# A change to a kernel

A Trainium2 kernel in raw Bass. Each change is traced through the code before it is run; then its result is given, and at the end why.

## The inputs

The reference program's inputs, by name, type and shape:

~~~text
L0_attn_x: float32 [32, 256, 128]
L0_attn_W_in: float32 [512, 128]
L0_attn_conv_w: float32 [256, 1, 4]
L0_attn_conv_b: float32 [256]
L0_attn_W_x: float32 [288, 256]
L0_attn_W_dt: float32 [256, 256]
L0_attn_b_dt: float32 [256]
L0_attn_A_log: float32 [256, 16]
L0_attn_D: float32 [256]
L0_attn_W_out: float32 [128, 256]
L0_ffn_w_gate: float32 [128, 8]
L0_ffn_w1: float32 [8, 128, 256]
L0_ffn_w3: float32 [8, 128, 256]
L0_ffn_w2: float32 [8, 256, 128]
~~~

## The kernel

This version passes the check below. Parts that the changes do not touch are left out, as marked.

~~~python
import concourse.bass as bass
from concourse import mybir
from contextlib import ExitStack
F32 = mybir.dt.float32
F32R = mybir.dt.float32r
I32 = mybir.dt.int32
U32 = mybir.dt.uint32
ALU = mybir.AluOpType
ACT = mybir.ActivationFunctionType
AX_X = mybir.AxisListType.X
P = 128
BATCH, SEQ, D = 32, 256, 128
TOKENS = BATCH * SEQ
TILES = TOKENS // P
GROUP = 512
GROUPS = TOKENS // GROUP
GT = GROUP // P
SPG = GROUP // SEQ
INNER, STATE, TAPS = 256, 16, 4
HALVES = INNER // P
EXPERTS, HID, TOP_K = 8, 256, 2
SLOTS = 512
PAIRS = TOKENS * TOP_K
SUB = SLOTS // 2
FULL = PAIRS // SLOTS - 1
MIXED = EXPERTS // 2
MOE_TILES = FULL + MIXED + 1
HALF = MOE_TILES - 1
ENTRIES = FULL + 2 * MIXED + 1
BINS = 2 * EXPERTS
STEPS_T = TOKENS // SUB
NONE = 1000.0
EPS = 1e-5
QUARTERS = 4
FILLED = 16 * 2 * GT
QT = TILES // QUARTERS
OWN, SHARE, HOME = D, D + 2, D + 4
ROW = D + 5
STEPS_A = 12
EXP_CAP = 40.0
SLOT3 = 3
REGION = TOKENS + SLOTS
CHUNKS = ((0, 1), (1, 3))
CHOICES = ((0, 1), (1, 2), (3, 1))
ROWS_V = (13,)
ROWS_P = (1, 3, 5, 6, 9, 11, 14)
ROWS_A = tuple(g for g in range(GROUPS) if g not in ROWS_V + ROWS_P)
BLOCK = 2 * GT
BLOCKS = TILES // BLOCK
STORED = (STEPS_A - 2) // 2
SUMS = ((6, 7), (0, 1, 2, 3, 4, 5))
EARLY = (6, 7)
STORES = (5, 6)
OUTS = 8
CHAIN = 7
TABLES_AT = 78
def block_kernel(nc, x, W_in, conv_w, conv_b, W_x, W_dt, b_dt, A_log, D_skip, W_out,
                 w_gate, w1, w3, w2, out):
    xs_dram = nc.dram_tensor("moe_in", (EXPERTS * REGION, ROW), F32, kind="Internal").ap()
    yt_dram = nc.dram_tensor("moe_out", (PAIRS, D), F32, kind="Internal").ap()
    ctx = ExitStack()
    with ctx:
        def sb(name, shape, dt=F32):
            return ctx.enter_context(nc.sbuf_tensor(name, shape, dt))
        def pb(name):
            return ctx.enter_context(nc.psum_tensor(name, [P, 2 * GROUP], F32))
        def sem(name):
            return ctx.enter_context(nc.semaphore(name))
        xacc = sb("xacc", [P, TILES, D])
        xnT = sb("xnT", [P, TOKENS])
        xn = sb("xn", [P, TILES * ROW])
        xn_row = xn[:, :].rearrange("p (t r) -> p t r", r=ROW)
        WinT = sb("WinT", [P, 2 * INNER])
        Wc = sb("Wc", [P, HALVES, INNER])
        WgB = sb("WgB", [P, 4, P])
        WoT = sb("WoT", [P, HALVES, D])
        cw = sb("cw", [P, HALVES, TAPS])
        cb = sb("cb", [P, HALVES])
        bdt = sb("bdt", [P, HALVES])
        dsk = sb("dsk", [P, HALVES])
        dsk8 = sb("dsk8", [P, HALVES])
        wg = sb("wg", [P, EXPERTS])
        ident = sb("ident", [P, P])
        slot_u = sb("slot_u", [P, TOP_K, TILES], U32)
        eid_i = sb("eid_i", [P, ENTRIES], I32)
        src_i = sb("src_i", [P, ENTRIES], I32)
        dst_u = sb("dst_u", [P, MOE_TILES, GT], U32)
        pad_i = sb("pad_i", [P, EXPERTS], I32)
        nbdt = sb("nbdt", [P, HALVES])
# ... lines 90 to 96 left out
        acc = sb("acc", [P, HALVES, GROUP])
        xc = sb("xc", [P, SLOT3, HALVES, GROUP])
        sz = sb("sz", [P, SLOT3, HALVES, GROUP])
        ebuf = sb("ebuf", [P, HALVES, GROUP])
        th = sb("th", [P, HALVES, GROUP])
        al = sb("al", [P, HALVES, GROUP])
        gbuf = sb("gbuf", [P, HALVES, GROUP])
        hbuf = sb("hbuf", [P, HALVES, GROUP])
        Wtap = sb("Wtap", [P, TAPS, P])
        y2 = sb("y2", [P, HALVES, GROUP])
        thg = sb("thg", [P, SLOT3, 2, GROUP])
        whi = sb("whi", [P, 2, 2 * HID], F32R)
        wlo = sb("wlo", [P, 2, 2 * HID], F32R)
        whix = sb("whix", [P, 2 * HID], F32R)
        wlox = sb("wlox", [P, 2 * HID], F32R)
        xhi = sb("xhi", [P, 2, SLOTS], F32R)
        xlo = sb("xlo", [P, 2, SLOTS], F32R)
        def in_xn(at, n):
            return xn[:, at:at + n]
        spent = OUTS * GROUP
        w13 = [xnT[:, spent + 512 * b:spent + 512 * (b + 1)] for b in range(2)]
# ... lines 118 to 124 left out
        def flat(t):
            return t.rearrange("p a b -> p (a b)")
# ... lines 127 to 161 left out
        def je(t):
            return t.rearrange("p (j e) -> p j e", e=EXPERTS)
        L = je(hbuf[:, 0, :])
# ... lines 165 to 181 left out
        PA, PB, PC, PD = pb("PA"), pb("PB"), pb("PC"), pb("PD")
# ... lines 183 to 221 left out
        s_u = sem("s_u")
        s_g = sem("s_g")
        s_abs = sem("s_abs")
        s_exp = sem("s_exp")
        s_ln = sem("s_ln")
        s_dt = sem("s_dt")
        s_th = sem("s_th")
        s_al = sem("s_al")
        s_thg = sem("s_thg")
        s_ch = sem("s_ch")
        s_y2 = sem("s_y2")
        s_out = sem("s_out")
        s_add = sem("s_add")
        s_w13 = [sem(f"s_w13_{b}") for b in range(2)]
        s_w2 = [sem(f"s_w2_{b}") for b in range(2)]
        s_xs = [sem(f"s_xs_{b}") for b in range(2)]
        s_ys = [sem(f"s_ys_{b}") for b in range(OUTS)]
        s_w13x = [sem(f"s_w13x_{m}") for m in range(MIXED)]
        s_w2x = [sem(f"s_w2x_{m}") for m in range(MIXED)]
# ... lines 241 to 252 left out
        s_yc = sem("s_yc")
# ... lines 254 to 267 left out
            def whole(g):
                step(g, g % SLOT3, g + 1 < GROUPS, 0 <= g < GROUPS, 1 <= g <= GROUPS, g >= 2)
# ... lines 270 to 279 left out
        def logits_at(q):
            return (q + 1) % 2 * 512 + q // 2 * 256
        def rows_v(quarters):
            return sum(g < quarters * QT // GT for g in ROWS_V)
        def rows_a(quarters):
            return sum(g < quarters * QT // GT for g in ROWS_A)
        def rows_p(quarters):
            return sum(g < quarters * QT // GT for g in ROWS_P)
        def choices(n):
            return sum(q0 < CHUNKS[n][0] + CHUNKS[n][1] for q0, _ in CHOICES)
        def rows_at(t, n):
            if isinstance(t, int):
                return sum(32 if FULL <= u < HALF else 16 for u in range(t % 2, t + 1, 2))
            return n * 16 + 16
        def slots(t):
            return SUB if isinstance(t, int) and t == HALF else SLOTS
        def halves(ap, t):
            n = slots(t)
            return ap if n == SLOTS else ap.rearrange("p (c s) -> p c s", c=HALVES)[:, :, 0:n]
        def is_mixed(t):
            return isinstance(t, int) and FULL <= t < HALF
        @block.sync
        def _(sp):
# ... lines 303 to 320 left out
            def entry(table, t, last):
                at = slice(t, t + 1) if isinstance(t, int) else bass.ds(t, 1)
                return sp.value_load(table[0:1, at], min_val=0, max_val=last)
            def load_weights(t, b):
                e = entry(eid_i, t, EXPERTS - 1)
                sp.wait_ge(s_whi, t - 1)
                sp.wait_ge(s_wlo, t - 1)
                dst = w13[b].rearrange("p (a h) -> p a h", a=2)
                sp.dma_start(dst[:, 0, :], w1[bass.ds(e, 1)].rearrange("e d h -> d (e h)")).then_inc(s_w13[b], 16)
                sp.dma_start(dst[:, 1, :], w3[bass.ds(e, 1)].rearrange("e d h -> d (e h)")).then_inc(s_w13[b], 16)
            def load_rows(t, b):
                row = entry(src_i, t, EXPERTS * REGION - SLOTS)
                sp.wait_ge(s_T, t - 1)
                sp.wait_ge(s_part, t - 1)
                sp.wait_ge(s_dst, t - 1)
                sp.dma_start(xs[b],
                             xs_dram[bass.ds(row, SLOTS), :].rearrange("(j p) d -> p j d", p=P)).then_inc(s_xs[b], 16)
            def load_up_last(t, b):
                at = FULL + 2 * (t - FULL) if t >= FULL else t
                e = entry(eid_i, at, EXPERTS - 1)
                sp.wait_ge(s_whi, t - 1)
                sp.wait_ge(s_wlo, t - 1)
                dst = w13[b].rearrange("p (a h) -> p a h", a=2)
                sp.dma_start(dst[:, 0, :], w1[bass.ds(e, 1)].rearrange("e d h -> d (e h)")).then_inc(s_w13[b], 16)
                sp.dma_start(dst[:, 1, :], w3[bass.ds(e, 1)].rearrange("e d h -> d (e h)")).then_inc(s_w13[b], 16)
                parts = 2 if is_mixed(t) else 1
                n = slots(t) // parts
                for h in range(parts):
                    row = entry(src_i, at + h, EXPERTS * REGION - SLOTS)
                    if h == 0:
                        sp.wait_ge(s_T, t - 1)
                        sp.wait_ge(s_part, t - 1)
                        sp.wait_ge(s_dst, t - 1)
                    sp.dma_start(xs[b][:, h * (n // P):(h + 1) * (n // P), :],
                                 xs_dram[bass.ds(row, n), :].rearrange("(j p) d -> p j d", p=P)).then_inc(s_xs[b], 16)
                return e
            def load_down_last(t, b, e):
                sp.wait_ge(s_y, t - 1)
                sp.dma_start(w2b[b].rearrange("p (o k d) -> p o k d", o=1, k=HALVES),
                             w2[bass.ds(e, 1)].rearrange("e (k p) d -> p e k d", p=P)).then_inc(s_w2[b], 16)
            def load_down(t, b):
                e = entry(eid_i, t, EXPERTS - 1)
                sp.wait_ge(s_y, t - 1)
                sp.dma_start(w2b[b].rearrange("p (o k d) -> p o k d", o=1, k=HALVES),
                             w2[bass.ds(e, 1)].rearrange("e (k p) d -> p e k d", p=P)).then_inc(s_w2[b], 16)
            sp.wait_ge(s_eid, 1)
            sp.wait_ge(s_zrow, 1)
            for e in range(EXPERTS):
                row = entry(pad_i, e, EXPERTS * REGION - SLOTS)
                sp.dma_start(xs_dram[bass.ds(row, SLOTS), :].rearrange("(j p) d -> p j d", p=P),
                             zrow[:, :, :].broadcast_to([P, GT, ROW])).then_inc(s_fill, 16)
            sp.wait_ge(s_fill, 16 * EXPERTS)
            def store_base(k):
                sp.wait_ge(s_add, 2 * k + 3)
                at = slice(k * BLOCK, (k + 1) * BLOCK)
                sp.dma_start(out_t[:, at], xacc[:, at]).then_inc(s_base, 16)
            for k in range(STORED - 1):
                store_base(k)
            sp.wait_ge(s_xp, 12)
            sp.wait_ge(s_z, 12)
            first = []
            for t in range(2):
                e = entry(eid_i, t, EXPERTS - 1)
                first.append(entry(src_i, t, EXPERTS * REGION - SLOTS))
                dst = w13[t].rearrange("p (a h) -> p a h", a=2)
                sp.dma_start(dst[:, 0, :], w1[bass.ds(e, 1)].rearrange("e d h -> d (e h)")).then_inc(s_w13[t], 16)
                sp.dma_start(dst[:, 1, :], w3[bass.ds(e, 1)].rearrange("e d h -> d (e h)")).then_inc(s_w13[t], 16)
# ... lines 388 to 403 left out
                load_rows(i * 2 + 5, 1)
            t = 2 + (FULL - 4) // 2 * 2
            load_down(t, t % 2)
            held = {t + 2: load_up_last(t + 2, t % 2)}
            load_down(t + 1, (t + 1) % 2)
            for t in range(t + 2, MOE_TILES):
                if t + 1 < MOE_TILES:
                    held[t + 1] = load_up_last(t + 1, (t + 1) % 2)
                load_down_last(t, t % 2, held[t])
            for k in STORES:
                sp.wait_ge(s_got[k], 16 * TOP_K)
                sp.wait_ge(s_add, 2 * k + 3)
                at = slice(k * BLOCK, (k + 1) * BLOCK)
                sp.dma_start(out_t[:, at], xacc[:, at]).then_inc(s_store, 16)
            last = ((TILES - BLOCK, GT), (TILES - GT, 2), (TILES - 2, 2))
            sp.wait_ge(s_got[BLOCKS - 1], 16 * TOP_K)
            for n, (j, jn) in enumerate(last):
                sp.wait_ge(s_add, GROUPS + n)
                sp.dma_start(out_t[:, j:j + jn], xacc[:, j:j + jn]).then_inc(s_store, 16)
            sp.wait_ge(s_store, 16 * (len(STORES) + len(last)))
        @block.gpsimd
        def _(gp):
# ... lines 426 to 437 left out
            gp.iota(iot[:, 136 + STORED * BLOCK:136 + TILES], [[TOP_K * P * BLOCK, BLOCKS - STORED], [1, BLOCK]],
                    base=STORED * TOP_K * P * BLOCK, channel_multiplier=BLOCK).then_inc(s_cst, 1)
            gp.iota(iot[:, 200:201], [[0, 1]], base=PAIRS, channel_multiplier=1).then_inc(s_cst, 1)
            gp.wait_ge(s_cst, 13)
# ... lines 442 to 454 left out
            def normalise(g):
                q = g * GT // QT
                gp.wait_ge(s_shift, q + 1)
                for t in range(g * GT, (g + 1) * GT):
                    at = slice(t - q * QT, t - q * QT + 1)
                    last = gp.tensor_scalar(xn_row[:, t, 0:D], xacc[:, t, :], rstd[:, q, at], shift[:, q, at],
                                            ALU.mult, ALU.add)
                last.then_inc(s_xnp, 1)
# ... lines 463 to 468 left out
            def follow(i):
# ... lines 470 to 481 left out
                elif i >= 39:
                    gp.wait_ge(s_ch, min(1 + (i - 39) * CHAIN // 9, (STEPS_A - 2) * CHAIN))
            for n, (q0, qn) in enumerate(CHUNKS):
                gp.wait_ge(s_slot, n + 1)
# ... lines 486 to 495 left out
            for t in range(MOE_TILES):
                gp.wait_ge(s_dst, t + 1)
                gp.wait_ge(s_yc, t + 1)
                for j in range(slots(t) // P):
                    if j == 1:
                        gp.wait_ge(s_h1, min(t + 3, MOE_TILES))
                    elif j == 2:
                        gp.wait_ge(s_h3, min(t + 3, MOE_TILES))
                    elif j == 3:
                        gp.wait_ge(s_T, min(t + 4, MOE_TILES))
                    gp.indirect_dma_start(yt_dram, bass.IndirectOffsetOnAxis(ap=dst_u[:, t, j:j + 1], axis=0),
                                          yo[t % OUTS][:, j, :], None, bounds_check=PAIRS - 1, oob_is_err=False).then_inc(s_ys[t % OUTS], 16)
            for b in range(OUTS):
                gp.wait_ge(s_ys[b], 16 * sum(slots(t) // P for t in range(b, MOE_TILES, OUTS)))
            gp.wait_ge(s_base, 16 * STORED)
            for some in SUMS:
                for c in range(TOP_K):
# ... lines 513 to 523 left out
        def _(pe):
# ... lines 525 to 555 left out
            def logits(g):
                pe.wait_ge(s_xnT, g + 1)
                q = g * GT // QT
                if q >= 2:
                    pe.wait_ge(s_lcp, q - 1)
                for j in range(GT * g, GT * g + GT):
                    at = logits_at(q) + (j - q * QT) * EXPERTS
                    last = pe.matmul(PC[:, at:at + P], xnT[:, j * P:(j + 1) * P],
                                     wg[:, :].unsqueeze(1).broadcast_to([P, P // EXPERTS, EXPERTS]),
                                     start=True, stop=True)
                last.then_inc(s_lg, 1)
            def ranks(n):
                q0, qn = CHUNKS[n]
                pe.wait_ge(s_msk, choices(n))
                m = msk[:, q0 * QT:(q0 + qn) * QT, :].rearrange("p j e -> p (j e)")
                at, to = q0 * QT * EXPERTS, (q0 + qn) * QT * EXPERTS
                pe.matmul(PD[:, at:to], tri, m, start=True, stop=True).then_inc(s_rk, 1)
                pe.matmul(PD[:, 512 + at:512 + to], ones_pp, m, start=True, stop=True).then_inc(s_rk, 1)
            def gates(g, slot, b):
                static = isinstance(g, int)
                if not (static and g < 1):
                    pe.wait_ge(s_thg, g)
                else:
                    pe.wait_ge(s_slot, len(CHUNKS))
                for n in range(2):
                    for k in range(HALVES):
                        last = pe.matmul(PD[:, n * GROUP:(n + 1) * GROUP], WgB[:, n * 2 + k, :],
                                         xc[:, slot, k, :], start=(k == 0), stop=(k == 1))
                last.then_inc(s_g, 1)
            def out(g, slot, b):
                static = isinstance(g, int)
                pe.wait_ge(s_y2, g - 1)
                if b:
                    pe.wait_ge(s_sz, g + 1)
                else:
                    pe.wait_ge(s_add, g - 1)
                for j in range(GT):
                    for k in range(HALVES):
                        last = pe.matmul(PB[:, j * D:(j + 1) * D], y2[:, k, j * P:(j + 1) * P], WoT[:, k, :],
                                         start=(k == 0), stop=(k == 1))
                last.then_inc(s_out, 1)
            def project(g, slot, b):
                static = isinstance(g, int)
                pe.wait_ge(s_xc, g + 1)
                if not (static and g < 1):
                    pe.wait_ge(s_dt, g)
                else:
                    pe.wait_ge(s_lcp, QUARTERS)
                for c_ in range(HALVES):
                    for k in range(HALVES):
                        last = pe.matmul(PC[:, c_ * GROUP:(c_ + 1) * GROUP], Wc[:, k, c_ * P:(c_ + 1) * P],
                                         xc[:, slot, k, :], start=(k == 0), stop=(k == 1))
                last.then_inc(s_u, 1)
            def source(g, at=0, n=GROUP):
                return xnT[:, bass.ds(g * GROUP + (GROUP + at), n)] if not isinstance(g, int) else \
                    xnT[:, (g + 1) * GROUP + at:(g + 1) * GROUP + at + n]
            def convolved(g):
                pe.matmul(PA[:, GROUP:2 * GROUP], WinT[:, P:2 * P], source(g), start=True, stop=True).then_inc(s_xr, 1)
                pe.matmul(PA[:, SEQ:GROUP], WinT[:, 0:P], source(g, SEQ, SEQ), start=True, stop=True)
                for j in range(TAPS):
                    last = pe.matmul(PA[:, j:SEQ], Wtap[:, TAPS - 1 - j, :], source(g, 0, SEQ - j),
                                     start=(j == 0), stop=(j == TAPS - 1))
                last.then_inc(s_xp, 1)
            def gated(g):
                for c_ in range(HALVES):
                    last = pe.matmul(PB[:, c_ * GROUP:(c_ + 1) * GROUP],
                                     WinT[:, INNER + c_ * P:INNER + (c_ + 1) * P], source(g), start=True, stop=True)
                last.then_inc(s_z, 1)
            def mix(g, slot, a, b, c, d):
                static = isinstance(g, int)
                if a and not (static and g == STEPS_A):
                    if not (static and g + 1 < 1):
                        pe.wait_ge(s_taps, g + 1)
                    if static and g == 0:
                        pe.wait_ge(s_xc, 1)
                    convolved(g)
                if d:
                    out(g, slot, b)
                if b:
                    project(g, slot, b)
                if a:
                    if not (static and g + 1 < 1):
                        pe.wait_ge(s_sz, g + 1)
                    if d:
                        pe.wait_ge(s_add, g)
                    gated(g)
                if b:
                    if static and g == STEPS_A:
                        pe.wait_ge(s_yc, MOE_TILES)
                    gates(g, slot, b)
            def rows(g, between=None):
                if g in ROWS_P:
                    pe.wait_ge(s_xnp, ROWS_P.index(g) + 1)
                elif g in ROWS_V:
                    pe.wait_ge(s_xn, ROWS_V.index(g) + 1)
                else:
                    pe.wait_ge(s_xna, ROWS_A.index(g) + 1)
                if g >= 2:
                    pe.wait_ge(s_xnT, g - 1)
                for j in range(GT):
                    t = g * GT + j
                    at = (g % 2) * 512 + j * P
                    last = pe.transpose(PA[:, at:at + P], xn_row[:, t, 0:D], ident[:, :])
                last.then_inc(s_xt, 1)
                if between:
                    between()
                if g * GT % QT:
                    logits(g - 1)
                if (g + 1) * GT % QT == 0:
                    logits(g)
# ... lines 666 to 674 left out
            for g in range(11, GROUPS):
                rows(g)
            pe.wait_ge(s_xnT, GROUPS)
            pe.wait_ge(s_wcp, 3)
            convolved(-1)
# ... lines 680 to 686 left out
            def transp(t, n, b, first):
                pe.wait_ge(s_xs[b], rows_at(t, n))
                if not first:
                    pe.wait_ge(s_xhi, t)
                    pe.wait_ge(s_xlo, t)
                for j in range(slots(t) // P):
                    last = pe.transpose(PD[:, j * P:(j + 1) * P], xs[b][:, j, 0:D], ident[:, :])
                last.then_inc(s_T, 1)
            def up(t, b, first):
                pe.wait_ge(s_wlo, t + 1)
                pe.wait_ge(s_xhi, t + 1)
                for m, (ps, free, done) in enumerate(((PA, s_sil, s_h1), (PB, s_hid, s_h3))):
                    if not first:
                        pe.wait_ge(free, t)
                    elif m == 0:
                        pe.wait_ge(s_taps, STEPS_A + 1)
                    else:
                        pe.wait_ge(s_sz, STEPS_A + 1)
                        pe.wait_ge(s_add, STEPS_A - 1)
                    out_c = [ps[:, c_ * SLOTS:(c_ + 1) * SLOTS] for c_ in range(HALVES)]
                    w_c = [slice(m * HID + c_ * P, m * HID + (c_ + 1) * P) for c_ in range(HALVES)]
                    for o, at in zip(out_c, w_c):
                        pe.matmul(o, whi[:, b, at], xhi[:, b, :], start=True, stop=False)
                        pe.matmul(o, wlo[:, b, at], xhi[:, b, :], start=False, stop=False)
                    pe.wait_ge(s_xlo, t + 1)
                    for o, at in zip(out_c, w_c):
                        last = pe.matmul(o, whi[:, b, at], xlo[:, b, :], start=False, stop=True)
                    last.then_inc(done, 1)
# ... lines 715 to 733 left out
            def down(t, n, b, first):
# ... lines 735 to 739 left out
                if not first:
                    pe.wait_ge(s_yc, t)
                for j in range(slots(t) // P):
                    for k in range(HALVES):
                        last = pe.matmul(PD[:, 512 + j * D:512 + (j + 1) * D],
                                         hid[b][:, k * SLOTS + j * P:k * SLOTS + (j + 1) * P],
                                         (w2x[t - FULL] if mixed and j >= GT // 2 else w2b[b])[:, k * D:(k + 1) * D],
                                         start=(k == 0), stop=(k == 1))
                last.then_inc(s_y, 1)
            pe.wait_ge(s_thg, STEPS_A)
            transp(0, 0, 0, True)
            up(0, 0, True)
            transp(1, 0, 1, False)
            up(1, 1, False)
            transp(2, 1, 0, False)
            down(0, 0, 0, True)
            with pe.Fori(0, (FULL - 4) // 2) as i:
                up(i * 2 + 2, 0, False)
                transp(i * 2 + 3, i + 1, 1, False)
# ... lines 759 to 762 left out
            for t in range(2 + (FULL - 4) // 2 * 2, MOE_TILES):
# ... lines 764 to 769 left out
                down(t - 1, (t - 1) // 2, (t - 1) % 2, False)
            pe.wait_ge(s_sil, MOE_TILES)
            convolved(STEPS_A)
            t = MOE_TILES - 1
            down(t, t // 2, t % 2, False)
            pe.wait_ge(s_hid, MOE_TILES)
            mixer(pe, mix, STEPS_A, GROUPS - 1)
            g = GROUPS - 1
# ... lines 778 to 780 left out
            out(g + 1, (g + 1) % SLOT3, False)
            pe.wait_ge(s_add, GROUPS)
            for h in range(2):
                pe.wait_ge(s_y2, GROUPS + h)
                for j in range(2 * h, 2 * h + 2):
                    at = h * GROUP + j * D
# ... lines 787 to 791 left out
        def _(act):
            act.preload_act_table_set("natural_log_exp_and_others")
            def setup(r):
                act.wait_ge(s_wtp, (0, 3, 1, 2).index(r) + 1)
                if r == 0:
                    act.activation(WinT[:, :], PB[:, 0:512], ACT.Copy).then_inc(s_wcp, 1)
                    act.activation(wdtT, PB[:, 512:1024].rearrange("p (a b) -> p a b", a=2), ACT.Copy).then_inc(s_wcp, 1)
                elif r == 3:
                    act.activation(Wtap[:, :, :], PB[:, 0:512].rearrange("p (a b) -> p a b", a=TAPS),
                                   ACT.Copy).then_inc(s_wcp, 1)
                elif r == 1:
                    act.activation(WoT[:, :, :], PB[:, 0:256].rearrange("p (a b) -> p a b", a=2), ACT.Copy,
                                   scale=-0.125).then_inc(s_wcp, 1)
                    act.activation(WgB[:, :, :], PB[:, 512:1024].rearrange("p (a b) -> p a b", a=4),
                                   ACT.Copy).then_inc(s_wcp, 1)
                else:
                    act.activation(Wc[:, :, :], PB[:, 0:512].rearrange("p (a b) -> p a b", a=2),
                                   ACT.Copy).then_inc(s_wcp, 1)
                    act.activation(dsk8[:, :], dsk[:, :], ACT.Copy, scale=-8.0).then_inc(s_wcp, 1)
                    act.activation(nbdt[:, :], bdt[:, :], ACT.Copy, scale=-1.0).then_inc(s_wcp, 1)
                    act.activation(bdt05[:, :], bdt[:, :], ACT.Copy, scale=0.05).then_inc(s_wcp, 1)
            def softmax_exp(n):
                q0, qn = CHUNKS[n]
                J = slice(q0 * QT, (q0 + qn) * QT)
                act.wait_ge(s_dlt, choices(n))
                act.activation(den[:, J], dlt[:, J], ACT.Exp).then_inc(s_edl, 1)
            def normalise(g):
                q = g * GT // QT
                act.wait_ge(s_shift, q + 1)
                for t in range(g * GT, (g + 1) * GT):
                    at = slice(t - q * QT, t - q * QT + 1)
                    last = act.activation(xn_row[:, t, 0:D], xacc[:, t, :], ACT.Identity,
                                          bias=shift[:, q, at], scale=rstd[:, q, at])
                last.then_inc(s_xna, 1)
            def root(q):
                act.wait_ge(s_var, q + 1)
                act.activation(lnv[:, q], var[:, q], ACT.Ln).then_inc(s_lnv, 1)
                act.wait_ge(s_lnv, q + 1)
                act.activation(rst[:, q], lnv[:, q], ACT.Exp, scale=-0.5).then_inc(s_std, 1)
            def take(g):
                act.wait_ge(s_xt, g + 1)
                act.activation(xnT[:, g * GROUP:(g + 1) * GROUP], PA[:, (g % 2) * 512:(g % 2) * 512 + 512],
                               ACT.Copy).then_inc(s_xnT, 1)
# ... lines 835 to 868 left out
            act.activation(acc[:, 0, SEQ:GROUP], PA[:, SEQ:GROUP], ACT.Identity,
                           bias=cb[:, 0:1], scale=cw[:, 0, TAPS - 1:TAPS]).then_inc(s_tap0, 1)
            setup(1)
            softmax_exp(1)
# ... lines 873 to 878 left out
            act.wait_ge(s_z, 1)
            act.activation(sz[:, 0].rearrange("p a b -> p (a b)"), PB[:, :], ACT.Silu).then_inc(s_sz, 1)
            def mix(g, slot, a, b, c, d, held=False):
                static = isinstance(g, int)
                nxt = (slot + 1) % SLOT3
                def conv():
                    act.wait_ge(s_xr, g + 2)
                    if not (static and g + 1 < 1):
                        act.wait_ge(s_xc, g + 1)
                    act.activation(acc[:, 1, :], PA[:, GROUP:2 * GROUP], ACT.Identity,
                                   bias=cb[:, 1:2], scale=cw[:, 1, TAPS - 1:TAPS])
                    act.wait_ge(s_xp, g + 2)
                    if not (static and g < 2):
                        act.wait_ge(s_ch, g * CHAIN - CHAIN)
                    act.activation(xc[:, nxt, 0, 0:SEQ], PA[:, 0:SEQ], ACT.Silu, bias=cb[:, 0:1])
                    act.activation(acc[:, 0, SEQ:GROUP], PA[:, SEQ:GROUP], ACT.Identity,
                                   bias=cb[:, 0:1], scale=cw[:, 0, TAPS - 1:TAPS]).then_inc(s_tap0, 1)
                def decay():
                    act.wait_ge(s_dt, g)
                    if not (static and g < 2):
                        act.wait_ge(s_ch, g * CHAIN - 2 * CHAIN + 1)
                    for c_ in range(HALVES):
                        last = act.activation(th[:, c_, :], ebuf[:, c_, :], ACT.Tanh, scale=0.05,
                                              bias=bdt05[:, c_:c_ + 1])
                    last.then_inc(s_th, 1)
                    act.wait_ge(s_th, g)
                    if not (static and g < 2):
                        act.wait_ge(s_ch, g * CHAIN - 2 * CHAIN + 5)
                    act.activation(al[:, :, :], th[:, :, :], ACT.Copy, bias=0.5, scale=0.5).then_inc(s_al, 1)
                if c and static and g == STEPS_A:
                    decay()
# ... lines 910 to 913 left out
                if b:
                    act.preload_act_table_set("natural_log_exp_and_others")
                    act.wait_ge(s_u, g + 1)
                    if not (static and g < 1):
                        act.wait_ge(s_th, g)
                    for c_ in range(HALVES):
                        last = act.activation(ebuf[:, c_, :], PC[:, c_ * GROUP:(c_ + 1) * GROUP], ACT.Abs,
                                              bias=bdt[:, c_:c_ + 1])
                    last.then_inc(s_abs, 1)
                    act.wait_ge(s_abs, g + 1)
                    act.activation(ebuf[:, :, :], ebuf[:, :, :], ACT.Exp, scale=-1.0).then_inc(s_exp, 1)
                    act.wait_ge(s_exp, g + 1)
                    act.activation(ebuf[:, :, :], ebuf[:, :, :], ACT.Ln, bias=1.0).then_inc(s_ln, 1)
                    act.preload_act_table_set("silu_and_others")
                if a and not held:
                    act.wait_ge(s_z, g + 2)
                    act.activation(sz[:, nxt].rearrange("p a b -> p (a b)"), PB[:, :], ACT.Silu).then_inc(s_sz, 1)
                if b:
                    act.wait_ge(s_g, g + 1)
                    act.activation(thg[:, slot].rearrange("p a b -> p (a b)"), PD[:, :], ACT.Tanh,
                                   scale=0.5).then_inc(s_thg, 1)
                if a and not held:
                    act.wait_ge(s_taps, g + 2)
                    act.activation(xc[:, nxt].rearrange("p a b -> p (a b)")[:, SEQ:2 * GROUP], flat(acc[:, :, :])[:, SEQ:2 * GROUP],
                                   ACT.Silu).then_inc(s_xc, 1)
            mixer(act, mix, 0, 1)
            act.wait_ge(s_tab, 1)
            mixer(act, mix, 1, STEPS_A - 1)
            def round_w(t, n, b, first):
                act.wait_ge(s_w13[b], n * 32 + 32)
                if not first:
                    act.wait_ge(s_h3, t - 1)
                act.activation(whi[:, b, :], w13[b], ACT.Copy).then_inc(s_whi, 1)
            def round_mixed(t, b):
                m = t - FULL
                act.wait_ge(s_w13x[m], 32)
                if m:
                    act.wait_ge(s_h3, t)
                act.activation(whix[:, :], w13x[m], ACT.Copy).then_inc(s_whix, 1)
            def second(m):
                return act.value_load(eid_i[0:1, FULL + 2 * m + 1:FULL + 2 * m + 2], min_val=0, max_val=EXPERTS - 1)
            def load_second_up(m):
                e = second(m)
                dst = w13x[m].rearrange("p (a h) -> p a h", a=2)
                act.dma_start(dst[:, 0, :], w1[bass.ds(e, 1)].rearrange("e d h -> d (e h)")).then_inc(s_w13x[m], 16)
                act.dma_start(dst[:, 1, :], w3[bass.ds(e, 1)].rearrange("e d h -> d (e h)")).then_inc(s_w13x[m], 16)
            def load_second_down(m):
                e = second(m)
                act.dma_start(w2x[m].rearrange("p (o k d) -> p o k d", o=1, k=HALVES),
                              w2[bass.ds(e, 1)].rearrange("e (k p) d -> p e k d", p=P)).then_inc(s_w2x[m], 16)
            def round_x(t, b):
                act.wait_ge(s_T, t + 1)
                act.activation(xhi[:, b, 0:slots(t)], PD[:, 0:slots(t)], ACT.Copy).then_inc(s_xhi, 1)
            def gate(t, first):
                act.wait_ge(s_h1, t + 1)
                if not first:
                    act.wait_ge(s_hid, t)
                act.activation(halves(sil, t), halves(PA[:, :], t), ACT.Silu).then_inc(s_sil, 1)
            def tile_step(t, n, b, more):
                if more:
                    round_w(t + 1, n + b, 1 - b, False)
                gate(t, False)
                if more and isinstance(t, int) and is_mixed(t + 1):
                    round_mixed(t + 1, 1 - b)
                if more:
                    round_x(t + 1, 1 - b)
# ... lines 980 to 983 left out
            act.wait_ge(s_z, held + 2)
            act.activation(sz[:, STEPS_A % SLOT3].rearrange("p a b -> p (a b)"), PB[:, :], ACT.Silu).then_inc(s_sz, 1)
            round_w(1, 0, 1, True)
            act.wait_ge(s_taps, held + 2)
# ... lines 988 to 1010 left out
        def _(ve):
            count = [0]
            def link(ins):
                count[0] += 1
                ins.then_inc(s_dve, 1)
                ve.wait_ge(s_dve, count[0])
            ve.sem_inc(s_add, 1)
            def spread(q, j0, j1):
                if j0 == 0:
                    ve.wait_ge(s_x[q] if q else s_x0, 16)
                for j in range(j0, j1):
                    if q == 0 and j == QT // 2:
                        ve.wait_ge(s_x[q], 16)
                    last = ve.bn_stats(st[:, j, :], xacc[:, q * QT + j, :])
                link(last)
            def variance(q):
                for j in range(QT):
                    last = ve.bn_aggr(mv[:, q, j, :], st[:, j, :])
                link(last)
                ve.tensor_scalar(var[:, q], mv[:, q, :, 1], EPS, None, ALU.add).then_inc(s_var, 1)
                ve.wait_ge(s_var, q + 1)
            def factors(q):
                ve.wait_ge(s_std, q + 1)
                link(ve.tensor_tensor(nrt, var[:, q], rst[:, q], ALU.mult))
                link(ve.scalar_tensor_tensor(nrt, nrt, -0.5, rst[:, q], ALU.mult, ALU.mult))
                link(ve.scalar_tensor_tensor(rstd[:, q], nrt, 1.5, rst[:, q], ALU.add, ALU.mult))
                ve.scalar_tensor_tensor(shift[:, q], mv[:, q, :, 0], -1.0, rstd[:, q],
                                        ALU.mult, ALU.mult).then_inc(s_shift, 1)
            def scale(g):
                q = g * GT // QT
                ve.wait_ge(s_shift, q + 1)
                for t in range(g * GT, (g + 1) * GT):
                    at = slice(t - q * QT, t - q * QT + 1)
                    last = ve.tensor_scalar(xn_row[:, t, 0:D], xacc[:, t, :], rstd[:, q, at], shift[:, q, at],
                                            ALU.mult, ALU.add)
                last.then_inc(s_xn, 1)
            def pick(logit, best, oh, t_, c_, shape):
                rev_b = rev.unsqueeze(1).broadcast_to(shape)
                link(ve.reduce_max(best, logit, AX_X))
                link(ve.tensor_tensor(t_, logit, best.unsqueeze(2).broadcast_to(shape), ALU.is_equal))
                link(ve.tensor_tensor(t_, t_, rev_b, ALU.mult))
                link(ve.reduce_max(c_, t_, AX_X))
                link(ve.tensor_tensor(oh, rev_b, c_.unsqueeze(2).broadcast_to(shape), ALU.is_equal))
            def take_logits(q):
                ve.wait_ge(s_lg, (q + 1) * QT // GT)
                at, Q = logits_at(q), slice(q * QT, (q + 1) * QT)
                ve.tensor_copy(L[:, Q, :], je(PC[:, at:at + QT * EXPERTS])).then_inc(s_lcp, 1)
            def chunk(n):
                q0, qn = CHUNKS[n]
                return q0 * QT, qn * QT, slice(q0 * QT, (q0 + qn) * QT)
            def choose(n):
                q0, qn = CHOICES[n]
                j0, jn, J = q0 * QT, qn * QT, slice(q0 * QT, (q0 + qn) * QT)
                shape = [P, jn, EXPERTS]
                ve.wait_ge(s_lcp, (j0 + jn) // QT)
                pick(L[:, J, :], m1[:, J], oh1[:, J, :], tmp[:, J, :], xn_row[:, J, OWN], shape)
                link(ve.scalar_tensor_tensor(L2[:, J, :], oh1[:, J, :], -3.0e38, L[:, J, :], ALU.mult, ALU.add))
                pick(L2[:, J, :], m2[:, J], oh2[:, J, :], tmp[:, J, :], xn_row[:, J, OWN + 1], shape)
                ve.tensor_tensor(msk[:, J, :], oh1[:, J, :], oh2[:, J, :], ALU.add).then_inc(s_msk, 1)
                ve.tensor_tensor(dlt[:, J], m2[:, J], m1[:, J], ALU.subtract).then_inc(s_dlt, 1)
# ... lines 1071 to 1090 left out
            def chain(g, slot, part):
                prv = (slot + 2) % SLOT3
                gates = thg[:, prv]
                def step(ins):
                    ins.then_inc(s_ch, 1)
                def after(n):
                    ve.wait_ge(s_ch, g * CHAIN - CHAIN + n)
                if part == 0:
                    ve.wait_ge(s_th, g)
                    step(ve.scalar_tensor_tensor(gbuf[:, :, :], th[:, :, :], -1.0, xc[:, prv], ALU.add, ALU.mult))
                    ve.wait_ge(s_al, g)
                    step(ve.tensor_scalar(al[:, :, :], al[:, :, :], 0.01, 0.99, ALU.max, ALU.min))
                elif part == 1:
                    after(2)
                    step(ve.memset(al[:, :, :].rearrange("p a (s l) -> p a s l", s=SPG)[:, :, :, 0], 0.0))
                    ve.wait_ge(s_thg, g)
                    step(ve.scalar_tensor_tensor(gbuf[:, :, :], gates[:, 0:1, :].broadcast_to([P, HALVES, GROUP]), 1.0,
                                                 gbuf[:, :, :], ALU.add, ALU.mult))
                elif part == 2:
                    after(4)
                    for c_ in range(HALVES):
                        last = ve.tensor_tensor_scan(hbuf[:, c_, :], al[:, c_, :], gbuf[:, c_, :], 0.0, ALU.mult, ALU.add)
                    step(last)
                elif part == 3:
                    after(5)
                    step(ve.scalar_tensor_tensor(hbuf[:, :, :], gates[:, 1:2, :].broadcast_to([P, HALVES, GROUP]), 1.0,
                                                 hbuf[:, :, :], ALU.add, ALU.mult))
                else:
# ... lines 1119 to 1131 left out
            def softplus(g):
                ve.wait_ge(s_ln, g + 1)
                for c_ in range(HALVES):
                    last = ve.scalar_tensor_tensor(ebuf[:, c_, :], PC[:, c_ * GROUP:(c_ + 1) * GROUP],
                                                   nbdt[:, c_:c_ + 1], ebuf[:, c_, :], ALU.max, ALU.add)
                last.then_inc(s_dt, 1)
# ... lines 1138 to 1150 left out
            def add_out(g):
                static = isinstance(g, int)
                ve.wait_ge(s_out, g)
                if static and (g - 2) // 2 in EARLY:
                    ve.wait_ge(s_got[(g - 2) // 2], 16 * TOP_K)
                at = bass.ds(g * GT - 2 * GT, GT) if not static else slice((g - 2) * GT, (g - 1) * GT)
                ve.tensor_tensor(xacc[:, at, :], PB[:, 0:GROUP].rearrange("p (j d) -> p j d", j=GT),
                                 xacc[:, at, :], ALU.add).then_inc(s_add, 1)
# ... lines 1159 to 1180 left out
            def mix_before_experts(g, slot, a, b, c, d):
                tap(g, 1, 0)
                tap(g, 1, 1)
                add_out(g)
                chain(g, slot, 0)
                for j in (2, 3):
                    tap(g, j, 0)
                    tap(g, j, 1)
                softplus(g)
            H = QT // 2
# ... lines 1191 to 1259 left out
            def low(t, b, first):
                ve.wait_ge(s_xhi, t + 1)
                if not first:
                    ve.wait_ge(s_h3, t - 1)
                ve.tensor_tensor(xlo[:, b, 0:slots(t)], PD[:, 0:slots(t)], xhi[:, b, 0:slots(t)].bitcast(F32), ALU.subtract).then_inc(s_xlo, 1)
            def glu(t, b, first):
                ve.wait_ge(s_h3, t + 1)
                ve.wait_ge(s_sil, t + 1)
                if not first:
                    ve.wait_ge(s_y, t - 1)
                ve.tensor_tensor(halves(hid[b], t), halves(sil, t), halves(PB[:, :], t), ALU.mult).then_inc(s_hid, 1)
            def low_w(t, b, first):
                ve.wait_ge(s_whi, t + 1)
                if not first:
                    ve.wait_ge(s_h3, t - 1)
                ve.tensor_tensor(wlo[:, b, :], w13[b], whi[:, b, :].bitcast(F32), ALU.subtract).then_inc(s_wlo, 1)
            def tile_at(t):
                return slice(t, t + 1) if isinstance(t, int) else bass.ds(t, 1)
            def low_mixed(t, b):
                ve.wait_ge(s_whix, t - FULL + 1)
                if t > FULL:
                    ve.wait_ge(s_h3, t)
                ve.tensor_tensor(wlox[:, :], w13x[t - FULL], whix[:, :].bitcast(F32), ALU.subtract).then_inc(s_wlox, 1)
            def match(t, n, b, first):
# ... lines 1284 to 1287 left out
                if is_mixed(t):
                    at = FULL + 2 * (t - FULL)
                    for h in range(2):
                        J = slice(h * (GT // 2), (h + 1) * (GT // 2))
# ... lines 1292 to 1301 left out
            def share(t, b, first):
                ve.wait_ge(s_mine, t + 1)
                if not first:
                    ve.wait_ge(s_ps, t)
                n = slots(t) // P
                ve.tensor_tensor(part[:, 0:n, :], mine[:, 0:n, :], xs[b][:, 0:n, SHARE:SHARE + TOP_K],
                                 ALU.mult).then_inc(s_part, 1)
                ve.scalar_tensor_tensor(dst_u[:, tile_at(t), 0:n], mine[:, 0:n, 1].unsqueeze(1), float(P * BLOCK),
                                        xs[b][:, 0:n, HOME].unsqueeze(1), ALU.mult, ALU.add).then_inc(s_dst, 1)
            def sum_p(t, b, first):
                ve.wait_ge(s_part, t + 1)
                if not first:
                    ve.wait_ge(s_yc, t - 1)
                n = slots(t) // P
                ve.reduce_sum(slot_p[:, b, 0:n], part[:, 0:n, :], AX_X).then_inc(s_ps, 1)
            def scale_y(t, b, ring, used):
                ve.wait_ge(s_y, t + 1)
                ve.wait_ge(s_ps, t + 1)
                if used is not None:
                    ve.wait_ge(s_ys[ring], used * (16 * GT))
                n = slots(t) // P
                ve.tensor_tensor(yo[ring][:, 0:n, :], PD[:, 512:512 + n * D].rearrange("p (j d) -> p j d", j=n),
                                 slot_p[:, b, 0:n].unsqueeze(2).broadcast_to([P, n, D]), ALU.mult).then_inc(s_yc, 1)
            def tile_step_v(t, n, b, ring, used, early=False, last=False):
                if not last:
# ... lines 1327 to 1338 left out
            def static_step_v(t):
                u = t - 1
                tile_step_v(t, t // 2, t % 2, u % OUTS, u // OUTS if u >= OUTS else None, t < 2, t == MOE_TILES - 1)
# ... lines 1342 to 1413 left out
            for h in range(2):
                ve.wait_ge(s_out, GROUPS + 1 + h)
                ve.wait_ge(s_got[BLOCKS - 1], 16 * TOP_K)
                at = slice(TILES - GT + 2 * h, TILES - GT + 2 * h + 2)
                ve.tensor_tensor(xacc[:, at, :], PB[:, h * (GROUP + 2 * D):h * (GROUP + 2 * D) + 2 * D].rearrange("p (j d) -> p j d", j=2),
                                 xacc[:, at, :], ALU.add).then_inc(s_add, 1)
_INS = ['L0_attn_x', 'L0_attn_W_in', 'L0_attn_conv_w', 'L0_attn_conv_b', 'L0_attn_W_x', 'L0_attn_W_dt',
        'L0_attn_b_dt', 'L0_attn_A_log', 'L0_attn_D', 'L0_attn_W_out', 'L0_ffn_w_gate', 'L0_ffn_w1',
        'L0_ffn_w3', 'L0_ffn_w2']
_OUTS = [((BATCH, SEQ, D), 'float32')]
def kernel(**inputs):
# ... lines 1425 to 1430 left out
    for name in _INS:
        a = _np.ascontiguousarray(inputs[name])
        arrays[f"in_{name}_dram"] = a
        args.append(nc.dram_tensor(f"in_{name}_dram", a.shape, _mybir.dt.from_np(a.dtype), kind="ExternalInput").ap())
    for i, (shape, dtype) in enumerate(_OUTS):
        dt = _mybir.dt.from_np(_np.dtype(dtype))
        args.append(nc.dram_tensor(f"out_{i}_dram", shape, dt, kind="ExternalOutput").ap())
# ... lines 1438 to 1441 left out
~~~

## The check

Each version is built for the chip and then run in the instruction-level simulator with its race detector on. The run must end, and the outputs must be finite and agree with the reference within bounds. A version can fail by a data race, a semaphore race, a deadlock, NaN or inf, wrong values, a read of memory that it has not written, or a refusal by the build. The simulator fills memory that was never written with NaN and refuses most reads of bytes that still belong to an earlier tile.

## Change 1, to the kernel above

~~~diff
--- before.py
+++ after.py
@@ -72,7 +72,7 @@
         xn_row = xn[:, :].rearrange("p (t r) -> p t r", r=ROW)
         WinT = sb("WinT", [P, 2 * INNER])
         Wc = sb("Wc", [P, HALVES, INNER])
-        WgB = sb("WgB", [P, 4, P])
+        WgR = sb("WgR", [P, HALVES, 2])
         WoT = sb("WoT", [P, HALVES, D])
         cw = sb("cw", [P, HALVES, TAPS])
         cb = sb("cb", [P, HALVES])
@@ -105,6 +105,7 @@
         Wtap = sb("Wtap", [P, TAPS, P])
         y2 = sb("y2", [P, HALVES, GROUP])
         thg = sb("thg", [P, SLOT3, 2, GROUP])
+        gt = sb("gt", [2, GROUP])
         whi = sb("whi", [P, 2, 2 * HID], F32R)
         wlo = sb("wlo", [P, 2, 2 * HID], F32R)
         whix = sb("whix", [P, 2 * HID], F32R)
@@ -228,6 +229,7 @@
         s_th = sem("s_th")
         s_al = sem("s_al")
         s_thg = sem("s_thg")
+        s_gt = sem("s_gt")
         s_ch = sem("s_ch")
         s_y2 = sem("s_y2")
         s_out = sem("s_out")
@@ -363,6 +365,12 @@
                 sp.wait_ge(s_y, t - 1)
                 sp.dma_start(w2b[b].rearrange("p (o k d) -> p o k d", o=1, k=HALVES),
                              w2[bass.ds(e, 1)].rearrange("e (k p) d -> p e k d", p=P)).then_inc(s_w2[b], 16)
+            def spread_gates(g):
+                sp.wait_ge(s_gt, g + 1)
+                if g >= 3:
+                    sp.wait_ge(s_ch, (g - 3) * CHAIN + 6)
+                for n in range(2):
+                    sp.dma_start(thg[:, g % SLOT3, n, :], gt[n:n + 1, :].broadcast_to([P, GROUP])).then_inc(s_thg, 16)
             sp.wait_ge(s_eid, 1)
             sp.wait_ge(s_zrow, 1)
             for e in range(EXPERTS):
@@ -374,8 +382,10 @@
                 sp.wait_ge(s_add, 2 * k + 3)
                 at = slice(k * BLOCK, (k + 1) * BLOCK)
                 sp.dma_start(out_t[:, at], xacc[:, at]).then_inc(s_base, 16)
-            for k in range(STORED - 1):
-                store_base(k)
+            for g in range(STEPS_A):
+                if g >= 4 and g % 2 == 0 and g // 2 - 2 < STORED - 1:
+                    store_base(g // 2 - 2)
+                spread_gates(g)
             sp.wait_ge(s_xp, 12)
             sp.wait_ge(s_z, 12)
             first = []
@@ -410,6 +420,8 @@
                 if t + 1 < MOE_TILES:
                     held[t + 1] = load_up_last(t + 1, (t + 1) % 2)
                 load_down_last(t, t % 2, held[t])
+            for g in range(STEPS_A, GROUPS):
+                spread_gates(g)
             for k in STORES:
                 sp.wait_ge(s_got[k], 16 * TOP_K)
                 sp.wait_ge(s_add, 2 * k + 3)
@@ -574,13 +586,11 @@
             def gates(g, slot, b):
                 static = isinstance(g, int)
                 if not (static and g < 1):
-                    pe.wait_ge(s_thg, g)
+                    pe.wait_ge(s_gt, g)
                 else:
                     pe.wait_ge(s_slot, len(CHUNKS))
-                for n in range(2):
-                    for k in range(HALVES):
-                        last = pe.matmul(PD[:, n * GROUP:(n + 1) * GROUP], WgB[:, n * 2 + k, :],
-                                         xc[:, slot, k, :], start=(k == 0), stop=(k == 1))
+                for k in range(HALVES):
+                    last = pe.matmul(PD[0:2, 0:GROUP], WgR[:, k, :], xc[:, slot, k, :], start=(k == 0), stop=(k == 1))
                 last.then_inc(s_g, 1)
             def out(g, slot, b):
                 static = isinstance(g, int)
@@ -746,7 +756,7 @@
                                          (w2x[t - FULL] if mixed and j >= GT // 2 else w2b[b])[:, k * D:(k + 1) * D],
                                          start=(k == 0), stop=(k == 1))
                 last.then_inc(s_y, 1)
-            pe.wait_ge(s_thg, STEPS_A)
+            pe.wait_ge(s_gt, STEPS_A)
             transp(0, 0, 0, True)
             up(0, 0, True)
             transp(1, 0, 1, False)
@@ -802,7 +812,7 @@
                 elif r == 1:
                     act.activation(WoT[:, :, :], PB[:, 0:256].rearrange("p (a b) -> p a b", a=2), ACT.Copy,
                                    scale=-0.125).then_inc(s_wcp, 1)
-                    act.activation(WgB[:, :, :], PB[:, 512:1024].rearrange("p (a b) -> p a b", a=4),
+                    act.activation(WgR[:, :, :], PB[:, 512:1024].rearrange("p (n k b) -> p k n b", n=2, k=HALVES)[:, :, :, 0],
                                    ACT.Copy).then_inc(s_wcp, 1)
                 else:
                     act.activation(Wc[:, :, :], PB[:, 0:512].rearrange("p (a b) -> p a b", a=2),
@@ -930,8 +940,9 @@
                     act.activation(sz[:, nxt].rearrange("p a b -> p (a b)"), PB[:, :], ACT.Silu).then_inc(s_sz, 1)
                 if b:
                     act.wait_ge(s_g, g + 1)
-                    act.activation(thg[:, slot].rearrange("p a b -> p (a b)"), PD[:, :], ACT.Tanh,
-                                   scale=0.5).then_inc(s_thg, 1)
+                    if not (static and g < 1):
+                        act.wait_ge(s_thg, g * 32)
+                    act.activation(gt[:, :], PD[0:2, 0:GROUP], ACT.Tanh, scale=0.5).then_inc(s_gt, 1)
                 if a and not held:
                     act.wait_ge(s_taps, g + 2)
                     act.activation(xc[:, nxt].rearrange("p a b -> p (a b)")[:, SEQ:2 * GROUP], flat(acc[:, :, :])[:, SEQ:2 * GROUP],
@@ -1103,7 +1114,7 @@
                 elif part == 1:
                     after(2)
                     step(ve.memset(al[:, :, :].rearrange("p a (s l) -> p a s l", s=SPG)[:, :, :, 0], 0.0))
-                    ve.wait_ge(s_thg, g)
+                    ve.wait_ge(s_thg, g * 32)
                     step(ve.scalar_tensor_tensor(gbuf[:, :, :], gates[:, 0:1, :].broadcast_to([P, HALVES, GROUP]), 1.0,
                                                  gbuf[:, :, :], ALU.add, ALU.mult))
                 elif part == 2:
~~~

### Trace

1. Hunks in order.
- `WgB [P,4,P]` becomes `WgR [P,HALVES,2]`. `gt [2,GROUP]` and semaphore `s_gt` are new.
- SP gains `spread_gates(g)`: wait on `s_gt`, and from g = 3 on `s_ch`, then two DMAs from `gt` into `thg[:, g % 3, n, :]`, each adding 16 to `s_thg`.
- The SP `store_base` loop is interleaved with spreads 0..11. Spreads 12..15 follow the last expert loads.
- PE `gates` waits on `s_gt` and writes `PD[0:2, 0:512]` with two matmuls. The PE wait before `transp(0...)` moves to `s_gt`.
- ACT `setup(1)` fills `WgR`. ACT Tanh waits for `s_thg >= g*32`, writes `gt` and increments `s_gt`.
- DVE chain part 1 waits for `s_thg >= g*32`.

2. Space. `WgB` used 4·128·4 = 2048 bytes per partition. `WgR` uses 2·2·4 = 16 and `gt` uses 512·4 = 2048, reserved on all partitions. Growth is 16 bytes. The printed buffers add up to about 197,000 bytes against roughly 212,992, and lines 90 to 96 are left out, so a full total cannot be formed. The growth is too small to carry a verdict.

3. Does `WgR` hold the right weights? The old layout was `WgB[:, n*2+k, m]` from PB column 512 + (2n+k)·128 + m. The new source view is `(n k b) -> p k n b` at b = 0, so `WgR[:,k,n]` takes column 512 + (2n+k)·128. The indices match `WgR[:, k, :]` in the matmul. One column replaces 128, which is right only if all b are equal. The PE part that fills PB is left out. The name WgB and chain's use of one gate row for both halves (`gates[:, 0:1, :].broadcast_to([P, HALVES, GROUP])`) agree with a gate shared by all channels. No printed line contradicts it.

4. Are the operands legal? Stationary is [128,2], moving is [128,512], and the output is partitions 0..1 × 512 fp32, one 2 KiB bank. The Trainium skill's PSUM page limits one matmul to one bank, and this fits. k = 0 has start and k = 1 accumulates in the same columns. ACT reads `PD[0:2, 0:GROUP]` and writes SBUF `gt`, both from partition 0. The `WgR` copy is 3-D on both sides. The DMA source is one SBUF partition repeated 128 times with a contiguous row. The DMA page says a source may repeat, as in a broadcast, and both rows lie inside `gt`. The destination names each element once.

5. Who orders `gt`? At g = 0 ACT writes it without a wait, as its first use. `s_gt` = 1 releases SP, which issues two DMAs taking `s_thg` from 0 to 32. At g = 1 ACT waits for 32, so both reads and both writes have landed. At g = 6 it waits for 192, and at g = 15 for 480. Closed by `act.wait_ge(s_thg, g * 32)`.

6. Can the counts of two groups mix in `s_thg`? Spread g+1 needs `s_gt >= g+2`. That increment follows ACT's wait for 32(g+1), the complete count of all earlier spreads. Only the two DMAs of one group are in flight, and every consumer waits for the full 32. The DMA page's warning about shared counts therefore finds no early pass here.

7. Does chain read complete gates? Step g reads slot (g-1) % 3 after `s_thg >= 32g`. g = 1: 32, group 0. g = 12: 384, group 11. g = 16: 512, group 15. Part 3 follows part 1 on DVE and its `after(5)` follows part 1's steps, so the same wait covers it.

8. Is a `thg` slot overwritten too soon? Spread 3 writes slot 0, last read by chain(2), whose count starts at 7. Part 0 gives 8 and 9, part 1 gives 10 and 11, part 2 gives 12, part 3 gives 13. An SP wait of (3-3)·7+6 = 6 would be chain(1)'s part 3 if chain(1) starts at 0. Group 0 is in fact read by chain(1), since `prv` is g-1, so the reader named just above was wrong: slot 0 belongs to chain(1), and count 6 is exactly its part 3. Spread 12 waits 69, while chain(10) starts at 63 and its part 3 gives 69. Spread 15 waits 90, while chain(13) starts at 84 and reaches 90 at part 3. The last part is in lines left out; whether it reads gates is not settled there.

9. PD reuse. PE `gates(g)` waits for `s_gt >= g`, which follows ACT's read of group g-1. At g = 0 the `s_slot` wait remains. At g = 12 the `s_yc >= MOE_TILES` wait remains. `transp(0...)` writes PD after `s_gt >= 12`, which follows ACT's twelfth read. PE no longer waits for `thg` itself, which it never touches.

10. Can SP's queue close a cycle in the steady phase? `store_base(0)` sits before spread 4 and needs `s_add >= 3`. `s_add` starts at 1 and `add_out(2)`, `add_out(3)` bring it to 3 within step 3, whose chain needs spread 2. `store_base(3)` sits before spread 10 and needs 9, reached in step 9, whose chain needs spread 8. Spread g's `s_ch` wait names chain(g-2), which needs spread g-3. Every edge points back. k runs 0..3 at g = 4, 6, 8, 10, so no store is lost.

11. Expert phase. SP passes spread 11 at `s_gt` = 12 and then issues the first weight DMAs. ACT's printed `round_w(1, 0, 1, True)` comes after the held step's sz write. The position of the held mix and `round_w(0...)` is in lines 980 to 983, left out. If the gates come first, as `held` suggests, nothing waits in a ring.

12. Tail. Spread 12 comes after every expert load, and `gates(12)` waits for `s_yc >= 36`, which needs only those loads. Spreads 13..15 need chains 11..13. The waits on `s_got` come later in SP, so a gather that waits on `s_add` is not held up by them.

13. Start. Spread 0 stands behind `s_eid`, `s_zrow` and `s_fill >= 128`. Chain(1) part 1 now needs spread 0. Does any producer of `s_eid` or `s_zrow` wait on `s_ch` above 3? GpSimd's `follow` waits on `s_ch` from i = 39 on, with 1 + (i-39)·7//9: i = 42 asks for 3, i = 43 for 4. An `s_eid` increment on GpSimd after such a wait would be a deadlock. The incrementing lines are left out. ACT's `act.wait_ge(s_tab, 1)` between step 0 and step 1 shows that `s_tab` is signalled before step 1's chain, which suggests early tables. This stays the riskiest unseen place. The fill DMAs themselves depend only on `pad_i` and `zrow`.

14. Aliases and leftovers. `thg` is now written by DMA after ACT's gate read, so everything that preceded ACT's old write through `s_g` still precedes it. Left-out lines could hold another wait on `s_thg`, but none is printed.

15. Weighing. No printed line yields a fault. The riskiest new access is the DMA rewrite of `thg[:, g % SLOT3]` against DVE's gate reads, closed by `sp.wait_ge(s_ch, (g - 3) * CHAIN + 6)`. The reuse of `gt` is closed by ACT's `s_thg` wait. The forecast is a pass, with the remaining doubt on a startup deadlock through `s_eid`.

Verdict before the run: it passes the check (chance of passing: 66 in 100).

### Result

The version was refused by the build.

~~~text
ValueError: Cannot broadcast partition dimension for SBTensorHandle or PSumTensorHandle
  line 1449, in kernel: block_kernel(nc, *args)
  line 303, in block_kernel: @block.sync
  line 388, in _: spread_gates(g)
  line 373, in spread_gates: sp.dma_start(thg[:, g % SLOT3, n, :], gt[n:n + 1, :].broadcast_to([P, GROUP])).then_inc(s_thg, 16)
~~~

## Trying a fix

The build stops in `spread_gates`, reached from `spread_gates(g)` in the sync block: `gt[n:n + 1, :].broadcast_to([P, GROUP])` asks an SBUF tensor's partition dimension to grow from 1 to 128. The message forbids that for SBUF and PSUM handles. The change's own DMA line sets it off; step 4 confused a repeated source, which a DMA may read, with a partition broadcast, which the builder refuses here. The other printed broadcast in a DMA, `zrow`, keeps its P partitions. A repair can repeat each row from memory without partitions. A DRAM pair of rows per group keeps the two-column matmul and the DMA spread, needs no reuse guard, and needs one full-count wait between store and spread. The existing waits on `s_thg` can stay.

~~~diff
--- before.py
+++ after.py
@@ -59,4 +59,5 @@
     xs_dram = nc.dram_tensor("moe_in", (EXPERTS * REGION, ROW), F32, kind="Internal").ap()
     yt_dram = nc.dram_tensor("moe_out", (PAIRS, D), F32, kind="Internal").ap()
+    gt_dram = nc.dram_tensor("gate_rows", (2 * GROUPS, GROUP), F32, kind="Internal").ap()
     ctx = ExitStack()
     with ctx:
@@ -231,4 +232,5 @@
         s_thg = sem("s_thg")
         s_gt = sem("s_gt")
+        s_gd = sem("s_gd")
         s_ch = sem("s_ch")
         s_y2 = sem("s_y2")
@@ -368,8 +370,11 @@
             def spread_gates(g):
                 sp.wait_ge(s_gt, g + 1)
+                sp.dma_start(gt_dram[2 * g:2 * g + 2, :], gt[:, :]).then_inc(s_gd, 16)
+                sp.wait_ge(s_gd, 16 * (g + 1))
                 if g >= 3:
                     sp.wait_ge(s_ch, (g - 3) * CHAIN + 6)
                 for n in range(2):
-                    sp.dma_start(thg[:, g % SLOT3, n, :], gt[n:n + 1, :].broadcast_to([P, GROUP])).then_inc(s_thg, 16)
+                    sp.dma_start(thg[:, g % SLOT3, n, :],
+                                 gt_dram[2 * g + n:2 * g + n + 1, :].broadcast_to([P, GROUP])).then_inc(s_thg, 16)
             sp.wait_ge(s_eid, 1)
             sp.wait_ge(s_zrow, 1)
~~~

The repeated source is now a DRAM row, outside the handles that the message names. `s_gd` reaches 16(g+1) only when group g's rows have landed, and each group has its own two rows. ACT's wait for 32g in `s_thg` follows the store as well, so `gt` stays safe. One semaphore and 64 KiB of DRAM are added. The larger risk was hidden by the refusal: spread 0 stands behind `s_eid`, whose producer is left out, so a startup deadlock remains possible. Chance of passing: 58 in 100.

The patched version passed the check.

The run confirms that a DRAM row may be repeated where the SBUF row was refused, and that with `s_gd` the check finds no race or deadlock; the doubt about `s_eid` in the forecast did not come true there. The patched version was not run on a chip. The patch cures the fault for the check and keeps the two-column matmul. It gives up the direct SBUF copy: SP issues a store and waits for it before each spread.

## Why change 1 failed

The deciding rule comes from the message: `broadcast_to` may not stretch the partition dimension of an SBUF or PSUM tensor. It is applied while the expression is evaluated, before any semaphore or schedule matters. Before the change no such row existed: the stationary `WgB[:, n * 2 + k, :]` had 128 columns, so the matmuls filled all 128 partitions of `PD` and the Tanh wrote `thg` on every partition directly.

On a chip. The build refuses this version, so no program exists and nothing reaches a chip.

On a chip. The build refuses this version, so no program exists and nothing reaches a chip.

The trace in hindsight. Step 4 went wrong: "The DMA source is one SBUF partition repeated 128 times with a contiguous row. The DMA page says a source may repeat, as in a broadcast". That page's rule is about which elements a DMA may name. Whether `broadcast_to` accepts a handle and a dim is a separate rule of the builder, and the message refuses the partition dim of an SBUF handle. Step 15 repeats the error with "No printed line yields a fault".

The printed code gave the warning. `zrow[:, :, :].broadcast_to([P, GT, ROW])` is sliced over all its partitions, and `gates[:, 0:1, :].broadcast_to([P, HALVES, GROUP])`, `rev.unsqueeze(1).broadcast_to(shape)` and the `wg` operand stretch a later dim. None of these stretches partitions, so the new operand had no precedent there and needed its own check.

Step 8 first named chain(2) as the reader of slot 0 and then corrected itself to chain(1); its counts 6, 69 and 90 hold. The failing version was never built, so its ordering was not run. The patched version keeps the waits on `s_gt`, `s_ch` and `s_thg` that steps 5 to 10 rely on, and it passed; the startup deadlock that step 13 feared did not appear in that run.

To carry over. When a change replicates one SBUF row across partitions, check which dim `broadcast_to` stretches: this builder refuses dim 0 of an SBUF or PSUM tensor even as a DMA source, while the same broadcast of a DRAM row was accepted.
